# Rebalancing the row-sort schedule inside the attention loop, with tidying of helpers and names across the attention, edge and ends phases

A Trainium2 kernel in raw Bass, reviewed for correctness before it was run.

## The reference

~~~python
import numpy as np
import jax
import jax.numpy as jnp
def _softmax(x, axis=-1):
    return jax.nn.softmax(x, axis=axis)
def _gelu(x):
    return jax.nn.gelu(x, approximate=True)
def _silu(x):
    return jax.nn.silu(x)
def _sigmoid(x):
    return jax.nn.sigmoid(x)
def _layernorm(x, axis=-1, eps=1e-05):
    m = jnp.mean(x, axis=axis, keepdims=True)
    v = jnp.var(x, axis=axis, keepdims=True)
    return (x - m) / jnp.sqrt(v + eps)
def _scatter_add(tgt, idx, src, axis=0):
    return tgt.at[idx].add(src)
def _segment_sum(src, seg, n):
    return jax.ops.segment_sum(src, seg, n)
kernel_name = 'mk_metaformer_d1_conv_nhwc256_r2_6b6798'
def setup_inputs(seed: int=0):
    np.random.seed(seed)
    _w = jnp.asarray
    def _rec_inputs():
        import jax
        import jax.numpy as jnp
        _gk = jax.random.key(seed)
        x = -0.000125 + 0.9999 * jax.random.normal(jax.random.fold_in(_gk, 1), (32, 32, 32, 128), jnp.float32)
        return x
    x = _rec_inputs()
    def _L0_conv_setup():
        import jax, jax.numpy as jnp
        import numpy as np
        M, H, W, D = (32, 32, 32, 128)
        WH, WW = (8, 8)
        SH, SW = (4, 4)
        NH = 8
        NEG = -1000000000.0
        NW = H // WH * (W // WW)
        WS = WH * WW
        def _window_partition(x):
            m, d = (x.shape[0], x.shape[-1])
            x = x.reshape(m, H // WH, WH, W // WW, WW, d)
            x = x.transpose(0, 1, 3, 2, 4, 5)
            return x.reshape(m * NW, WS, d)
        def _window_reverse(x):
            d = x.shape[-1]
            m = x.shape[0] // NW
            x = x.reshape(m, H // WH, W // WW, WH, WW, d)
            x = x.transpose(0, 1, 3, 2, 4, 5)
            return x.reshape(m, H, W, d)
        def _shift_mask():
            img = np.zeros((H, W), np.int32)
            cnt = 0
            for hs in (slice(0, -WH), slice(-WH, -SH), slice(-SH, None)):
                for ws_ in (slice(0, -WW), slice(-WW, -SW), slice(-SW, None)):
                    img[hs, ws_] = cnt
                    cnt += 1
            mw = img.reshape(H // WH, WH, W // WW, WW).transpose(0, 2, 1, 3).reshape(NW, WS)
            diff = mw[:, None, :] - mw[:, :, None]
            return jnp.asarray(np.where(diff != 0, NEG, 0.0).astype(np.float32))
        def _mhsa(x, w_qkv, b_qkv, w_o, b_o, mask):
            B, S, _ = x.shape
            hd = D // NH
            qkv = x @ w_qkv + b_qkv
            q, k, v = jnp.split(qkv, 3, axis=-1)
            q = q.reshape(B, S, NH, hd)
            k = k.reshape(B, S, NH, hd)
            v = v.reshape(B, S, NH, hd)
            scores = jnp.einsum('bqhd,bkhd->bhqk', q, k) / jnp.sqrt(jnp.float32(hd))
            if mask is not None:
                scores = scores + mask[:, None, :, :]
            attn = jax.nn.softmax(scores, axis=-1)
            out = jnp.einsum('bhqk,bkhd->bqhd', attn, v).reshape(B, S, D)
            return out @ w_o + b_o
        key = jax.random.key(seed)
        ks = jax.random.split(key, 4)
        return {'x': jax.random.normal(ks[0], (M, H, W, D), jnp.float32), 'w_qkv': 0.02 * jax.random.normal(ks[1], (D, 3 * D), jnp.float32), 'b_qkv': jnp.zeros((3 * D,), jnp.float32), 'w_o': 0.02 * jax.random.normal(ks[2], (D, D), jnp.float32), 'b_o': jnp.zeros((D,), jnp.float32)}
    _L0_conv_all = _L0_conv_setup()
    _L0_conv_in = {k: v for k, v in _L0_conv_all.items() if k in ('w_qkv', 'b_qkv', 'w_o', 'b_o')}
    del _L0_conv_all
    def _L0_ffn_setup():
        import jax, jax.numpy as jnp
        import numpy as np
        B, N, D = (16, 2048, 128)
        NUM_EXPERTS, TOP_K, HEADS = (4, 2, 4)
        N_EDGES = 524288
        LN_EPS = 1e-05
        def _layernorm(x, g, b):
            mu = x.mean(-1, keepdims=True)
            var = ((x - mu) ** 2).mean(-1, keepdims=True)
            return (x - mu) * jax.lax.rsqrt(var + LN_EPS) * g + b
        def _forward(x, edge_index, W_gat, att_src, att_dst, b_gat, ln_gamma, ln_beta, W1, b1, W2, b2):
            Bc, Nc, Dc = x.shape
            M = Bc * Nc
            x_flat = x.reshape(M, Dc)
            h = (x_flat @ W_gat).reshape(M, HEADS, NUM_EXPERTS)
            loops = jnp.arange(M, dtype=edge_index.dtype)
            src = jnp.concatenate([edge_index[0], loops])
            dst = jnp.concatenate([edge_index[1], loops])
            a_src = (h * att_src).sum(-1)
            a_dst = (h * att_dst).sum(-1)
            e = jax.nn.leaky_relu(a_src[src] + a_dst[dst], negative_slope=0.2)
            e_max = jax.ops.segment_max(e, dst, num_segments=M)
            ee = jnp.exp(e - e_max[dst])
            denom = jax.ops.segment_sum(ee, dst, num_segments=M)
            alpha = ee / (denom[dst] + 1e-16)
            msg = h[src] * alpha[:, :, None]
            agg = jax.ops.segment_sum(msg, dst, num_segments=M).reshape(M, HEADS * NUM_EXPERTS) + b_gat
            scores = _layernorm(agg, ln_gamma, ln_beta).reshape(M, HEADS, NUM_EXPERTS).mean(1)
            scores = scores.reshape(Bc, Nc, NUM_EXPERTS)
            topk_s, topk_i = jax.lax.top_k(scores, TOP_K)
            w = jax.nn.softmax(topk_s, axis=-1)
            out = jnp.zeros_like(x)
            for ei in range(NUM_EXPERTS):
                g = jnp.where(topk_i == ei, w, 0.0).sum(-1)
                hh = jax.nn.gelu(x @ W1[ei] + b1[ei], approximate=False)
                out = out + g[..., None] * (hh @ W2[ei] + b2[ei])
            return out
        key = jax.random.key(seed)
        ks = jax.random.split(key, 8)
        s = 0.05
        return {'x': jax.random.normal(ks[0], (B, N, D), jnp.float32), 'W_gat': jax.random.normal(ks[1], (D, HEADS * NUM_EXPERTS), jnp.float32) * s, 'att_src': jax.random.normal(ks[2], (HEADS, NUM_EXPERTS), jnp.float32) * s, 'att_dst': jax.random.normal(ks[3], (HEADS, NUM_EXPERTS), jnp.float32) * s, 'b_gat': jnp.zeros((HEADS * NUM_EXPERTS,), jnp.float32), 'ln_gamma': jnp.ones((HEADS * NUM_EXPERTS,), jnp.float32), 'ln_beta': jnp.zeros((HEADS * NUM_EXPERTS,), jnp.float32), 'W1': jax.random.normal(ks[4], (NUM_EXPERTS, D, 2 * D), jnp.float32) * s, 'b1': jnp.zeros((NUM_EXPERTS, 2 * D), jnp.float32), 'W2': jax.random.normal(ks[5], (NUM_EXPERTS, 2 * D, D), jnp.float32) * s, 'b2': jnp.zeros((NUM_EXPERTS, D), jnp.float32), 'edge_index': jax.random.randint(ks[6], (2, N_EDGES), 0, B * N, jnp.int32)}
    _L0_ffn_all = _L0_ffn_setup()
    _L0_ffn_in = {k: v for k, v in _L0_ffn_all.items() if k in ('W_gat', 'att_src', 'att_dst', 'b_gat', 'ln_gamma', 'ln_beta', 'W1', 'b1', 'W2', 'b2', 'edge_index')}
    del _L0_ffn_all
    return {'x': x, 'L0_conv_w_qkv': _L0_conv_in['w_qkv'], 'L0_conv_b_qkv': _L0_conv_in['b_qkv'], 'L0_conv_w_o': _L0_conv_in['w_o'], 'L0_conv_b_o': _L0_conv_in['b_o'], 'L0_ffn_W_gat': _L0_ffn_in['W_gat'], 'L0_ffn_att_src': _L0_ffn_in['att_src'], 'L0_ffn_att_dst': _L0_ffn_in['att_dst'], 'L0_ffn_b_gat': _L0_ffn_in['b_gat'], 'L0_ffn_ln_gamma': _L0_ffn_in['ln_gamma'], 'L0_ffn_ln_beta': _L0_ffn_in['ln_beta'], 'L0_ffn_W1': _L0_ffn_in['W1'], 'L0_ffn_b1': _L0_ffn_in['b1'], 'L0_ffn_W2': _L0_ffn_in['W2'], 'L0_ffn_b2': _L0_ffn_in['b2'], 'L0_ffn_edge_index': _L0_ffn_in['edge_index']}
def reference(x, L0_conv_w_qkv, L0_conv_b_qkv, L0_conv_w_o, L0_conv_b_o, L0_ffn_W_gat, L0_ffn_att_src, L0_ffn_att_dst, L0_ffn_b_gat, L0_ffn_ln_gamma, L0_ffn_ln_beta, L0_ffn_W1, L0_ffn_b1, L0_ffn_W2, L0_ffn_b2, L0_ffn_edge_index):
    import jax
    import jax.numpy as jnp
    def _L0_conv_ref(x, w_qkv, b_qkv, w_o, b_o):
        import jax, jax.numpy as jnp
        import numpy as np
        M, H, W, D = (32, 32, 32, 128)
        WH, WW = (8, 8)
        SH, SW = (4, 4)
        NH = 8
        NEG = -1000000000.0
        NW = H // WH * (W // WW)
        WS = WH * WW
        def _window_partition(x):
            m, d = (x.shape[0], x.shape[-1])
            x = x.reshape(m, H // WH, WH, W // WW, WW, d)
            x = x.transpose(0, 1, 3, 2, 4, 5)
            return x.reshape(m * NW, WS, d)
        def _window_reverse(x):
            d = x.shape[-1]
            m = x.shape[0] // NW
            x = x.reshape(m, H // WH, W // WW, WH, WW, d)
            x = x.transpose(0, 1, 3, 2, 4, 5)
            return x.reshape(m, H, W, d)
        def _shift_mask():
            img = np.zeros((H, W), np.int32)
            cnt = 0
            for hs in (slice(0, -WH), slice(-WH, -SH), slice(-SH, None)):
                for ws_ in (slice(0, -WW), slice(-WW, -SW), slice(-SW, None)):
                    img[hs, ws_] = cnt
                    cnt += 1
            mw = img.reshape(H // WH, WH, W // WW, WW).transpose(0, 2, 1, 3).reshape(NW, WS)
            diff = mw[:, None, :] - mw[:, :, None]
            return jnp.asarray(np.where(diff != 0, NEG, 0.0).astype(np.float32))
        def _mhsa(x, w_qkv, b_qkv, w_o, b_o, mask):
            B, S, _ = x.shape
            hd = D // NH
            qkv = x @ w_qkv + b_qkv
            q, k, v = jnp.split(qkv, 3, axis=-1)
            q = q.reshape(B, S, NH, hd)
            k = k.reshape(B, S, NH, hd)
            v = v.reshape(B, S, NH, hd)
            scores = jnp.einsum('bqhd,bkhd->bhqk', q, k) / jnp.sqrt(jnp.float32(hd))
            if mask is not None:
                scores = scores + mask[:, None, :, :]
            attn = jax.nn.softmax(scores, axis=-1)
            out = jnp.einsum('bhqk,bkhd->bqhd', attn, v).reshape(B, S, D)
            return out @ w_o + b_o
        m = x.shape[0]
        y = _mhsa(_window_partition(x), w_qkv, b_qkv, w_o, b_o, None)
        y = _window_reverse(y)
        ys = jnp.roll(y, shift=(-SH, -SW), axis=(1, 2))
        mask = jnp.broadcast_to(_shift_mask()[None], (m, NW, WS, WS)).reshape(m * NW, WS, WS)
        ys = _mhsa(_window_partition(ys), w_qkv, b_qkv, w_o, b_o, mask)
        ys = _window_reverse(ys)
        return jnp.roll(ys, shift=(SH, SW), axis=(1, 2))
    def _L0_ffn_ref(x, W_gat, att_src, att_dst, b_gat, ln_gamma, ln_beta, W1, b1, W2, b2, edge_index):
        import jax, jax.numpy as jnp
        import numpy as np
        B, N, D = (16, 2048, 128)
        NUM_EXPERTS, TOP_K, HEADS = (4, 2, 4)
        N_EDGES = 524288
        LN_EPS = 1e-05
        def _layernorm(x, g, b):
            mu = x.mean(-1, keepdims=True)
            var = ((x - mu) ** 2).mean(-1, keepdims=True)
            return (x - mu) * jax.lax.rsqrt(var + LN_EPS) * g + b
        def _forward(x, edge_index, W_gat, att_src, att_dst, b_gat, ln_gamma, ln_beta, W1, b1, W2, b2):
            Bc, Nc, Dc = x.shape
            M = Bc * Nc
            x_flat = x.reshape(M, Dc)
            h = (x_flat @ W_gat).reshape(M, HEADS, NUM_EXPERTS)
            loops = jnp.arange(M, dtype=edge_index.dtype)
            src = jnp.concatenate([edge_index[0], loops])
            dst = jnp.concatenate([edge_index[1], loops])
            a_src = (h * att_src).sum(-1)
            a_dst = (h * att_dst).sum(-1)
            e = jax.nn.leaky_relu(a_src[src] + a_dst[dst], negative_slope=0.2)
            e_max = jax.ops.segment_max(e, dst, num_segments=M)
            ee = jnp.exp(e - e_max[dst])
            denom = jax.ops.segment_sum(ee, dst, num_segments=M)
            alpha = ee / (denom[dst] + 1e-16)
            msg = h[src] * alpha[:, :, None]
            agg = jax.ops.segment_sum(msg, dst, num_segments=M).reshape(M, HEADS * NUM_EXPERTS) + b_gat
            scores = _layernorm(agg, ln_gamma, ln_beta).reshape(M, HEADS, NUM_EXPERTS).mean(1)
            scores = scores.reshape(Bc, Nc, NUM_EXPERTS)
            topk_s, topk_i = jax.lax.top_k(scores, TOP_K)
            w = jax.nn.softmax(topk_s, axis=-1)
            out = jnp.zeros_like(x)
            for ei in range(NUM_EXPERTS):
                g = jnp.where(topk_i == ei, w, 0.0).sum(-1)
                hh = jax.nn.gelu(x @ W1[ei] + b1[ei], approximate=False)
                out = out + g[..., None] * (hh @ W2[ei] + b2[ei])
            return out
        return _forward(x, edge_index, W_gat, att_src, att_dst, b_gat, ln_gamma, ln_beta, W1, b1, W2, b2)
    def _gn(v, G=32, eps=1e-05):
        B_, H_, W_, C_ = v.shape
        g = v.reshape(B_, H_, W_, G, C_ // G)
        m = jnp.mean(g, axis=(1, 2, 4), keepdims=True)
        s = jnp.var(g, axis=(1, 2, 4), keepdims=True)
        return ((g - m) / jnp.sqrt(s + eps)).reshape(v.shape)
    def _ln_c(v, eps=1e-06):
        m = jnp.mean(v, axis=-1, keepdims=True)
        s = jnp.var(v, axis=-1, keepdims=True)
        return (v - m) / jnp.sqrt(s + eps)
    def _ln_t(v, eps=1e-05):
        m = jnp.mean(v, axis=-1, keepdims=True)
        s = jnp.var(v, axis=-1, keepdims=True)
        return (v - m) / jnp.sqrt(s + eps)
    def _to_tokens(v):
        B_, H_, W_, C_ = v.shape
        return v.reshape(B_, H_ * W_, C_)
    def _from_tokens(t, like):
        return t.reshape(like.shape)
    x = x + _L0_conv_ref(_ln_c(x), L0_conv_w_qkv, L0_conv_b_qkv, L0_conv_w_o, L0_conv_b_o)
    t = _to_tokens(x)
    t = t + _L0_ffn_ref(_ln_t(t), L0_ffn_W_gat, L0_ffn_att_src, L0_ffn_att_dst, L0_ffn_b_gat, L0_ffn_ln_gamma, L0_ffn_ln_beta, L0_ffn_W1, L0_ffn_b1, L0_ffn_W2, L0_ffn_b2, L0_ffn_edge_index)
    x = _from_tokens(t, x)
    return x
_drawn_inputs = setup_inputs
def setup_inputs(seed=0):
    import zlib
    import numpy as np
    out = dict(_drawn_inputs(seed))
    spreads = {'L0_conv_b_qkv': (0.0, 0.1),
     'L0_conv_b_o': (0.0, 0.1),
     'L0_ffn_b_gat': (0.0, 0.1),
     'L0_ffn_ln_gamma': (1.0, 0.2),
     'L0_ffn_ln_beta': (0.0, 0.1),
     'L0_ffn_b1': (0.0, 0.1),
     'L0_ffn_b2': (0.0, 0.1)}
    factors = {'L0_conv_w_qkv': 2.95, 'L0_ffn_att_dst': 3.839}
    for name, (base, spread) in spreads.items():
        noise = np.random.default_rng([zlib.crc32(name.encode()), seed]).standard_normal(out[name].shape)
        drawn = base * np.exp(spread * noise) if base else spread * noise
        out[name] = jnp.asarray(drawn.astype(out[name].dtype))
    for name, factor in factors.items():
        out[name] = (out[name] * factor).astype(out[name].dtype)
    return out
~~~

## The kernel before

This version passed the check below.

Parts that the change does not touch are left out, as marked.

~~~python
from contextlib import ExitStack
import concourse.bass as bass
from concourse import mybir
F32 = mybir.dt.float32
I32 = mybir.dt.int32
BF16 = mybir.dt.bfloat16
ALU = mybir.AluOpType
ACT = mybir.ActivationFunctionType
AX_X = mybir.AxisListType.X
P = 128
BANK = 512
NODES = 32768
EDGES = 524288
NODE_BITS = 15
SORTED = EDGES + NODES
ROWS = SORTED // P
KEY_BASE = (1 << 23) >> NODE_BITS
def pair_views(tile, bit, direction):
    if direction is None:
        v = tile.rearrange("p (o b i) -> p o b i", b=2, i=1 << bit)
        return [(v[:, :, 0, :], v[:, :, 1, :])]
    hi, lo = max(bit, direction), min(bit, direction)
# ... lines 23 to 26 left out
COLS = EDGES // P
COL_BITS = COLS.bit_length() - 1
PART_BITS = P.bit_length() - 1
LEVELS = COL_BITS + PART_BITS
LOOP_ROWS = NODES // COLS
LOOPS_AT = P - 32
UCOLS = NODES // P
UPPER_BITS = UCOLS.bit_length() - 1
# ... lines 35 to 58 left out
def row_sort(dve, keys, sign, s_dst, s_src, s_piece):
    PIECE = COLS // 4
# ... lines 61 to 103 left out
ROW_SORTED = (1 + len(row_network())) % 2
def sort_partitions(nc, keys, sign, sorted_keys):
    network = partition_network()
    with ExitStack() as ctx:
        def sb(name, shape, dt):
            return ctx.enter_context(nc.sbuf_tensor("sort_" + name, shape, dt))
        def sem(name):
            return ctx.enter_context(nc.semaphore("sort_" + name))
# ... lines 112 to 116 left out
        banks = [ctx.enter_context(nc.psum_tensor(f"sort_bank{i}", [P, BANK], F32)) for i in range(8)]
# ... lines 118 to 126 left out
        class Walk:
# ... lines 128 to 134 left out
            def dst(self):
                return self.tiles[1 - self.at]
            def halves(self, i):
                n = self.src().shape[1]
                near = network[max(i - 1, 0)][0] == "turn" or network[min(i + 1, len(network) - 1)][0] == "turn"
# ... lines 140 to 229 left out
        def _(dve):
# ... lines 231 to 236 left out
            rows = loops[LOOPS_AT:P, :].bitcast(I32)
            dve.tensor_scalar(rows, rows, float(NODES), float(KEY_BASE), ALU.min, ALU.add).then_inc(s_loops, 1)
            dve.wait_ge(s_loops, 1)
            dve.tensor_scalar(rows, rows, NODE_BITS, None, ALU.logical_shift_left).then_inc(s_loops, 1)
            dve.wait_ge(s_loops, 2)
            for i, step, w in walk():
                src, dst = w.src(), w.dst()
                if step[0] in ("compare", "negate"):
                    for h, (lo, hi) in enumerate(w.halves(i)):
                        if i > 0 and network[i - 1][0] == "turn":
                            all_banks = hi == src.shape[1]
                            dve.wait_ge(s_out_a, w.out_a - (0 if all_banks else 4))
                            dve.wait_ge(s_out_v, w.out_v)
                        if step[0] == "negate":
# ... lines 251 to 279 left out
IMAGES = 32
SIDE = 32
TOKENS = SIDE * SIDE
TILES = TOKENS // P
WIN = 8
WTOK = WIN * WIN
WGRID = SIDE // WIN
SHIFT = 4
PAD = SIDE + SHIFT
HEADS = 8
HDIM = P // HEADS
PAIRS = WGRID * WGRID // 2
GROUPS = HEADS // 2
VW = 2 * (HDIM + 1)
GHEADS = 4
GDIM = 16
NROW = GDIM + 2 * GHEADS
RING_S = 4
RING_K = 4
NEG = -1.0e9
SCALE = HDIM ** -0.5
EPS_LN = 1e-6
EPS_TOKEN = 1e-5
# ... lines 303 to 317 left out
def attention(nc, x, w_qkv, b_qkv, w_o, b_o, w_gat, att_src, att_dst, edge_index, keys, sign,
              x2_out, tnT_out, node_rows):
    with ExitStack() as ctx:
        def sb(name, shape, dt=F32):
            return ctx.enter_context(nc.sbuf_tensor("attn_" + name, shape, dt))
        def ps(name):
            return ctx.enter_context(nc.psum_tensor("attn_" + name, [P, BANK], F32))
        def sem(name):
            return ctx.enter_context(nc.semaphore("attn_" + name))
# ... lines 327 to 356 left out
        S = [[sb(f"S{s}{i}", [P, HEADS, WTOK]) for i in range(RING_S)] for s in range(2)]
# ... lines 358 to 388 left out
        YC, ZC = 2 + WGRID, 4
# ... lines 390 to 405 left out
        TASKS = [("Ap0", 1), ("Bp0", 3), ("Av0", 0), ("Bv0", 2),
# ... lines 407 to 413 left out
        NAMES = [name for name, _ in TASKS]
        LAG = dict(TASKS)
        LAG.update(A=0, B=2)
        LAST_LAG = 4
        SLOT_TASKS = [4, 4, 2, 4, 3, 2, 4, 4]
# ... lines 419 to 452 left out
        STREAM = {"A": 0, "B": 1}
        block = ctx.enter_context(nc.Block())
        @block.sync
        def _(sp):
# ... lines 457 to 459 left out
            sp.dma_start(bias[:, 0:3], b_qkv.rearrange("(c p) -> p c", p=P),
                         allow_slow_non_contiguous=True).then_inc(s_w, 16)
            sp.dma_start(bias[:, 3:4], b_o.rearrange("(p o) -> p o", o=1), allow_slow_non_contiguous=True).then_inc(s_w, 16)
            sp.dma_start(attv[:, 0, :], att_src.rearrange("(o h) e -> o (h e)", o=1).to_broadcast([P, GDIM])).then_inc(s_w, 16)
            sp.dma_start(attv[:, 1, :], att_dst.rearrange("(o h) e -> o (h e)", o=1).to_broadcast([P, GDIM])).then_inc(s_w, 16)
# ... lines 465 to 492 left out
        def _(pool):
# ... lines 494 to 502 left out
            for s in range(2):
                pool.wait_ge(s_c, 4 + 2 * s)
                pool.memset(vx[s][0:WTOK, :, :, HDIM:HDIM + 1], 1.0).then_inc(s_c, 1)
                pool.wait_ge(s_c, 5 + 2 * s)
                pool.memset(vx[s][WTOK:P, :, :, VW - 1:VW], 1.0).then_inc(s_c, 1)
            pool.wait_ge(s_c, 8)
            pool.iota(hmi[:, 0, :], pattern=[[0, HEADS]], base=0, channel_multiplier=1).then_inc(s_c, 1)
            pool.wait_ge(s_c, 9)
            pool.iota(hmi[:, 1, :], pattern=[[1, HEADS]], base=0, channel_multiplier=0).then_inc(s_c, 1)
            pool.wait_ge(s_c, 10)
            pool.iota(mi[:, 0, :], pattern=[[0, WTOK]], base=0, channel_multiplier=1).then_inc(s_c, 1)
            pool.wait_ge(s_c, 11)
            pool.iota(mi[:, 1, :], pattern=[[1, WTOK]], base=0, channel_multiplier=0).then_inc(s_c, 1)
            pool.wait_ge(s_c, 12)
            pool.iota(signi[:, :], pattern=[[0, PART_BITS]], base=0, channel_multiplier=1).then_inc(s_c, 1)
            def masked_keys(s, n, lag, j):
# ... lines 519 to 525 left out
                k = kT[st][h][:, w * WTOK:(w + 2) * WTOK].rearrange("p (w k) -> p w k", w=2)
                shape = [P, 2, HEADS, WTOK]
                pool.tensor_tensor(km[st][:, j % RING_K], k.unsqueeze(2).to_broadcast(shape),
                                   hm[:, :].unsqueeze(1).unsqueeze(3).to_broadcast(shape), ALU.mult).then_inc(s_km[st], 1)
            def wrap(m):
# ... lines 531 to 540 left out
                for a in range(WGRID):
                    r = a * WIN + SHIFT
                    pool.tensor_copy(ywin[:, a, :, :].rearrange("p b (h c) -> p h b c", h=WIN),
                                     ypad[:, r:r + WIN, SHIFT:PAD].rearrange("p h (b c) -> p h b c", b=WGRID)
                                     ).then_inc(s_roll[0], 1)
# ... lines 546 to 556 left out
            MASKING = [[3], [4], [5], [6], [7], [], [8, 9], [10]]
# ... lines 558 to 570 left out
        def _(act):
# ... lines 572 to 577 left out
            def queries_or_keys(n, task):
                st, h, m = STREAM[task[0]], int(task[2]), n - LAG[task]
                t = take(n, task)
                if not first(m):
                    used = s_sc if task[1] == "q" else s_km
                    act.wait_ge(used[st], (m - 1) * PAIRS + 4 * h + 4)
                dst, col = ((qT, 0), (kT, 1))[task[1] == "k"]
                act.activation(dst[st][h][:, :], t[:, :], ACT.Identity, bias=bias[:, col:col + 1]).then_inc(s_free[bank_of(task)], 1)
            def values(n, task):
# ... lines 587 to 591 left out
                src = t[:, :].rearrange("p (w g d) -> p w g d", w=PAIRS, g=GROUPS)
                act.activation(vx[st][0:WTOK, w, :, 0:HDIM], src[0:WTOK], ACT.Copy)
                act.activation(vx[st][WTOK:P, w, :, HDIM + 1:VW - 1], src[WTOK:P], ACT.Copy).then_inc(s_free[bank_of(task)], 1)
            def attended(n, task):
                act.activation(attT[STREAM[task[0]]][:, :], take(n, task)[:, :], ACT.Identity, bias=bias[:, 2:3]
# ... lines 597 to 610 left out
            def tokens(n, task):
                m, i, b = n - LAG[task], int(task[2]), bank_of(task)
                t = take(n, task)
                if i == 0 and not first(m):
                    act.wait_ge(s_tst, 16 * m)
                act.activation(tnT[:, i * BANK:(i + 1) * BANK], t[:, :], ACT.Copy).then_inc(s_free[b], 1)
                act.wait_ge(s_free[b], count(n, task))
                act.sem_inc(s_ct, 1)
            def image(n, task):
                i, b = int(task[2]), bank_of(task)
                t = take(n, task)
                for a in range(2):
                    src = t[:, a * 256:(a + 1) * 256].rearrange("p (h b c) -> p h b c", h=WIN, b=WGRID)
                    out = wmaj[:, 2 * i + a, :, :].rearrange("p b (h c) -> p h b c", h=WIN)
                    last = act.activation(out, src, ACT.Copy)
                last.then_inc(s_free[b], 1)
            KINDS = {"Aq": queries_or_keys, "Ak": queries_or_keys, "Bq": queries_or_keys, "Bk": queries_or_keys,
# ... lines 628 to 641 left out
                        if not (isinstance(k, int) and first(m) and i < 2):
                            act.wait_ge(s_pv, k * PAIRS + i - 1)
                        act.activation(pT[st][i % 2][:, :, :], turn_bank[st][:, :].rearrange("p (g q) -> p g q", g=GROUPS),
                                       ACT.Copy).then_inc(s_pte[st], 1)
                    for task in slot_tasks(j):
                        if task[:2] in KINDS and active(task, n):
                            KINDS[task[:2]](n, task)
            steps(act, body)
        @block.tensor
        def _(pe):
            pe.wait_ge(s_w, 16 * 7)
            pe.wait_ge(s_c, 8)
            def take(n, task):
                b = bank_of(task)
                before = count(n, task) - 1
                if not (isinstance(before, int) and before == 0):
                    pe.wait_ge(s_free[b], before)
                return misc[b]
            def source(task):
                m, t = task[0], task
                return wmaj if m == "A" else ywin
            def wait_source(n, task):
                m = n - LAG[task]
                if task[0] == "A":
                    for i in range(2):
                        pe.wait_ge(s_free[bank_of(f"FT{i}")], done(f"FT{i}", m))
                else:
                    pe.wait_ge(s_roll[0], YC * m + YC)
            def queries_or_keys(n, task):
                h = int(task[2])
                t = take(n, task)
                if h == 0:
                    wait_source(n, task)
                w = wqkv[:, 0:P] if task[1] == "q" else wqkv[:, P:2 * P]
                return pe.matmul(t[:, :], w, source(task)[:, 2 * h:2 * h + 2].rearrange("p a b k -> p (a b k)"), start=True, stop=True)
            def values(n, task):
                h = int(task[2])
                t = take(n, task)
                wv = wqkv[:, 2 * P:3 * P].rearrange("p (g e d) -> p e g d", g=GROUPS, e=2)
                for i in range(PAIRS):
                    a, b = divmod(PAIRS * h + i, WGRID)
                    for e in range(2):
                        last = pe.matmul(t[e * WTOK:(e + 1) * WTOK, i * WTOK:(i + 1) * WTOK], source(task)[:, a, b, :], wv[:, e],
                                         start=True, stop=True)
                return last
            def attended(n, task):
                st, h = STREAM[task[0]], int(task[2])
                t = take(n, task)
                k = n - LAG[task] + LAG[task[0]]
                pe.wait_ge(s_nrm, k * PAIRS + 4 * h + 4)
                for i in range(PAIRS // 2):
                    last = pe.transpose(t[:, i * P:(i + 1) * P], att[h][:, i, st, :], ident[:, :])
                return last
            def projected(n, task):
                t = take(n, task)
                turned = f"{task[0]}o{task[2]}"
                pe.wait_ge(s_free[bank_of(turned)], done(turned, n - LAG[task]))
                return pe.matmul(t[:, :], wo[:, :], attT[STREAM[task[0]]][:, :], start=True, stop=True)
            def result(n, task):
                i = int(task[2])
                t = take(n, task)
# ... lines 703 to 714 left out
            def graph_features(n, task):
                t = take(n, task)
                pe.wait_ge(s_ct, 2 * (n - LAG[task]) + 2)
                for k in range(TILES):
                    last = pe.matmul(t[:, k * GDIM:(k + 1) * GDIM], tnT[:, k * P:(k + 1) * P], wgat[:, :], start=True, stop=True)
                return last
            KINDS = {"Aq": queries_or_keys, "Ak": queries_or_keys, "Bq": queries_or_keys, "Bk": queries_or_keys,
                     "Av": values, "Bv": values, "Ao": attended, "Bo": attended, "Ap": projected, "Bp": projected,
                     "CT": tiles, "FT": tiles, "CZ": result, "CH": graph_features}
            def scores(n, s, j):
# ... lines 725 to 730 left out
                for e in range(2):
                    w = (2 * j + e) % PAIRS
                    last = pe.matmul(score_bank[st][e * WTOK:(e + 1) * WTOK, :], qT[st][h][:, w * WTOK:(w + 1) * WTOK],
                                     km[st][:, j % RING_K, e].rearrange("p h k -> p (h k)"), start=True, stop=True)
                last.then_inc(s_sc[st], 1)
            def turn(n, s, j):
# ... lines 737 to 744 left out
            def weigh(n, j):
                if j >= 2 or not first(n):
                    pe.wait_ge(s_nrm, n * PAIRS + j - 1)
                for s in streams(n):
# ... lines 749 to 753 left out
                    for g in range(GROUPS):
                        for e in range(2):
                            c = st * GROUPS * VW + g * VW
                            last = pe.matmul(out_bank[j % 2][e * WTOK:(e + 1) * WTOK, c:c + VW],
                                             pT[st][j % 2][:, g, e * WTOK:(e + 1) * WTOK], vx[st][:, 2 * j + e, g, :],
                                             start=True, stop=True)
                last.then_inc(s_pv, 1)
            def body(n):
# ... lines 762 to 775 left out
        def _(dve):
# ... lines 777 to 781 left out
                dve.wait_ge(s_cv, cv[0])
            link(dve.tensor_scalar(hmi[:, 0, :], hmi[:, 0, :], 4, None, ALU.logical_shift_right))
            link(dve.tensor_tensor(hm[:, :], hmi[:, 0, :], hmi[:, 1, :], ALU.is_equal))
            link(dve.tensor_tensor(mi[:, 1, :], mi[:, 0, :], mi[:, 1, :], ALU.bitwise_xor))
            link(dve.tensor_scalar(mi[:, 2, :], mi[:, 1, :], 5, 1, ALU.logical_shift_right, ALU.bitwise_and))
            link(dve.tensor_scalar(mi[:, 3, :], mi[:, 1, :], 2, 1, ALU.logical_shift_right, ALU.bitwise_and))
            link(dve.tensor_scalar(mi[:, 0, :], mi[:, 0, :], 6, None, ALU.logical_shift_right))
            link(dve.tensor_tensor(mi[:, 3, :], mi[:, 3, :], mi[:, 0, :], ALU.mult))
            link(dve.tensor_tensor(mi[:, 0, :], mi[:, 2, :], mi[:, 3, :], ALU.max))
            big = NEG / SCALE
            link(dve.tensor_scalar(masks[:, 0, :], mi[:, 3, :], big, None, ALU.mult))
            link(dve.tensor_scalar(masks[:, 1, :], mi[:, 2, :], big, None, ALU.mult))
            link(dve.tensor_scalar(masks[:, 2, :], mi[:, 0, :], big, None, ALU.mult))
            for b in range(PART_BITS):
                last = dve.tensor_scalar(signi[:, b:b + 1], signi[:, b:b + 1], b, 1, ALU.logical_shift_right, ALU.bitwise_and)
            link(last)
            link(dve.tensor_scalar(sign[:, :], signi[:, :], -2.0, 1.0, ALU.mult, ALU.add))
            sorting = row_sort(dve, keys, sign, s_dst, s_src, s_piece)
            SORTING = [1, 2, 1, 0, 1, 2, 1, 0]
            def mask_of(j):
                row, right = j // 2 == WGRID - 1, j % 2 == 1
                return {(False, False): None, (False, True): 0, (True, False): 1, (True, True): 2}[(row, right)]
            def moments(ch, k, src, eps_col):
                for j in range(TILES):
                    last = dve.bn_stats(st6[k][:, j, :], src[:, j, :])
                ch.link(dve, last)
                for j in range(TILES):
                    last = dve.bn_aggr(mv[k][:, j, :], st6[k][:, j, :])
                ch.link(dve, last)
                v, h, y, t = (nw[k][:, i, :] for i in range(4))
                ch.link(dve, dve.tensor_scalar(v, mv[k][:, :, 1], eps[:, eps_col:eps_col + 1], None, ALU.add))
                ch.link(dve, dve.tensor_scalar(h.bitcast(I32), v.bitcast(I32), 1, None, ALU.logical_shift_right))
                ch.link(dve, dve.tensor_scalar(y.bitcast(I32), h.bitcast(I32), -1.0, float(0x5F3759DF), ALU.mult, ALU.add))
                for _ in range(4):
                    ch.link(dve, dve.tensor_tensor(t, y, y, ALU.mult))
                    ch.link(dve, dve.scalar_tensor_tensor(out=h, in0=t, scalar=-0.5, in1=v, op0=ALU.mult, op1=ALU.mult))
                    ch.link(dve, dve.scalar_tensor_tensor(out=y, in0=h, scalar=1.5, in1=y, op0=ALU.add, op1=ALU.mult))
# ... lines 819 to 877 left out
            def b_values(n, h):
# ... lines 879 to 883 left out
                src = misc[b][:, :].rearrange("p (w g d) -> p w g d", w=PAIRS, g=GROUPS)
                dve.tensor_copy(vx[1][0:WTOK, w, :, 0:HDIM], src[0:WTOK])
                dve.tensor_copy(vx[1][WTOK:P, w, :, HDIM + 1:VW - 1], src[WTOK:P]).then_inc(s_free[b], 1)
            def normalised_output(n, j):
                on = streams(n)
# ... lines 889 to 902 left out
            def less_maximum(n, j):
                full = [P, HEADS, WTOK]
                src = {}
                for s in streams(n):
# ... lines 907 to 912 left out
                    if s == "B":
                        if j == 0:
                            ch_m.start(m)
                        if mask_of(j) is not None:
                            ch_m.link(dve, dve.tensor_tensor(t, src[s], masks[:, mask_of(j), :].unsqueeze(1).to_broadcast(full), ALU.add))
                            src[s] = t
# ... lines 919 to 926 left out
            def body(n):
                for j in range(PAIRS):
# ... lines 929 to 931 left out
                    less_maximum(n, j)
                    for _ in range(SORTING[j]):
                        next(sorting, None)
                    if j == 0 and active("CT0", n):
# ... lines 936 to 952 left out
CHUNKS = 64
TC = ROWS // CHUNKS
HC = EDGES // P // CHUNKS
EXPERTS = 4
HIDDEN = 256
HB = HIDDEN // P
UNIT = NODES // CHUNKS
UTILES = UNIT // P
LOW = -1.0e38
HI = NODES // P
MCH, LCH, ACH = 0, GHEADS, 2 * GHEADS
RING = 8
def edges(nc, sorted_keys, node_rows, edge_index, tnT, W1, b1, W2, b2, state_rows, expert_out, last_state, first_start, hist_out):
    with ExitStack() as ctx:
        def sb(name, shape, dt=F32):
            return ctx.enter_context(nc.sbuf_tensor("edge_" + name, shape, dt))
        def ps(name):
            return ctx.enter_context(nc.psum_tensor("edge_" + name, [P, BANK], F32))
        def sem(name):
            return ctx.enter_context(nc.semaphore("edge_" + name))
# ... lines 973 to 986 left out
        G = [sb(f"G{b}", [P, TC, NROW]) for b in range(2)]
        O = [sb(f"O{b}", [P, TC + 1, NROW]) for b in range(2)]
# ... lines 989 to 1006 left out
        b2r = sb("b2r", [P, EXPERTS * P])
        xt = [sb(f"xt{b}", [P, UNIT]) for b in range(2)]
        hid = sb("hid", [P, EXPERTS * HB, UNIT])
        yo = [sb(f"yo{b}", [P, UTILES, EXPERTS * P]) for b in range(2)]
        hbank = [ps("hbank0"), ps("hbank1")]
# ... lines 1012 to 1023 left out
        s_st = [sem("s_st0"), sem("s_st1")]
        s_dx = [sem("s_dx0"), sem("s_dx1")]
        s_dxr = sem("s_dxr")
        s_oh = sem("s_oh")
        s_ohp = sem("s_ohp")
        s_hs = sem("s_hs")
        s_xt = [sem("s_xt0"), sem("s_xt1")]
        s_l1 = sem("s_l1")
        s_ge = sem("s_ge")
        s_l2 = sem("s_l2")
        s_y = sem("s_y")
        s_yst = [sem("s_yst0"), sem("s_yst1")]
        s_end = sem("s_end")
        s_passed = sem("s_passed")
        keys_prev = sorted_keys[0:SORTED, :].rearrange("(p r) o -> p (r o)", p=P)
        keys_here = sorted_keys[1:1 + SORTED, :].rearrange("(p r) o -> p (r o)", p=P)
        raw_dst = edge_index[1, :].rearrange("(p c) -> p c", p=P)
        st_rows = state_rows[0:SORTED, :].rearrange("(p r) d -> p r d", p=P)
        halves = NODES // CHUNKS
        per_img = 1024 // UNIT
        def chunks(eng, body):
            body(0, 0)
            body(1, 0)
            with eng.Fori(1, CHUNKS // 2 - 1) as i:
                for b in range(2):
                    body(b, i)
            for b in range(2):
                body(b, CHUNKS // 2 - 1)
        def first_of(b, i, n=1):
            return isinstance(i, int) and 2 * i + b < n
        def last_of(b, i, n=1):
            return isinstance(i, int) and 2 * i + b >= CHUNKS - n
        block = ctx.enter_context(nc.Block())
        @block.sync
        def _(sp):
            sp.dma_start(w1[:, :, :], W1.rearrange("e p f -> p e f")).then_inc(s_w, 16)
            sp.dma_start(w2[:, :, :, :].rearrange("p e h d -> p (e h) d"), W2.rearrange("e (h p) d -> p (e h) d", p=P)).then_inc(s_w, 16)
            sp.dma_start(b1c[:, :], b1.rearrange("e (h p) -> p (e h)", p=P), allow_slow_non_contiguous=True).then_inc(s_w, 16)
            sp.dma_start(b2r[:, :], b2.rearrange("(o e) d -> o (e d)", o=1).to_broadcast([P, EXPERTS * P])).then_inc(s_w, 16)
            def load_keys(b, c):
# ... lines 1064 to 1067 left out
            def load_x(b, i):
                sp.dma_start(xt[b][:, :], tnT[i][:, b * UNIT:(b + 1) * UNIT]).then_inc(s_xt[b], 16)
            load_keys(0, 0)
            load_keys(1, 1)
# ... lines 1072 to 1091 left out
            sp.dma_start(first_start, fmin[:, :]).then_inc(s_end, 16)
            sp.wait_ge(s_hs, CHUNKS)
            sp.dma_start(hist_out, hist[:, :]).then_inc(s_end, 16)
            sp.wait_ge(s_end, 48)
            for b in range(2):
                sp.wait_ge(s_st[b], 16 * CHUNKS // 2)
                sp.wait_ge(s_yst[b], 16 * CHUNKS // 2)
        @block.gpsimd
        def _(pool):
# ... lines 1101 to 1129 left out
        def _(pe):
            pe.wait_ge(s_w, 64)
            def body(b, i):
# ... lines 1133 to 1140 left out
                for k in range(EXPERTS * HB):
                    if k >= 2 or not first_of(b, i):
                        pe.wait_ge(s_ge, c * EXPERTS * HB + k - 1)
                    pe.matmul(hbank[k % 2][:, :], w1[:, k // HB, (k % HB) * P:(k % HB + 1) * P], xt[b][:, :],
                              start=True, stop=True).then_inc(s_l1, 1)
                pe.wait_ge(s_ge, (c + 1) * EXPERTS * HB)
                for t in range(UTILES):
                    if t >= 2 or not first_of(b, i):
                        pe.wait_ge(s_y, c * UTILES + t - 1)
                    for x in range(EXPERTS):
                        for h in range(HB):
                            last = pe.matmul(ybank[t % 2][:, x * P:(x + 1) * P], hid[:, x * HB + h, t * P:(t + 1) * P],
                                             w2[:, x, h, :], start=(h == 0), stop=(h == HB - 1))
                    last.then_inc(s_l2, 1)
            chunks(pe, body)
        @block.vector
        def _(dve):
            s_step = sem("s_step")
            per = {}
            class Steps:
                k = 0
            st = Steps()
            def link(ins, at):
                ins.then_inc(s_step, 1)
                st.k += 1
                dve.wait_ge(s_step, at + st.k)
            dve.wait_ge(s_c, 2)
            dve.wait_ge(s_w, 64)
            dve.tensor_copy(pos[:, :], posi[:, :])
            dve.tensor_copy(iob[:, :], io[:, :])
            dve.memset(hist[:, :], 0.0)
            dve.memset(fmin[:, :], 0.0)
            dve.memset(base[:, :], float(-ROWS))
            dve.memset(O[1][:, TC, MCH:LCH], LOW)
            dve.memset(O[1][:, TC, LCH:], 0.0).then_inc(s_cv, 1)
            dve.wait_ge(s_cv, 1)
            def decode(b, i, at):
# ... lines 1178 to 1184 left out
                dve.tensor_tensor(start[b][:, :], dst[:, 0, :], dst[:, 1, :], ALU.not_equal)
                dve.tensor_scalar(low[:, :], key[b][:, 1, :], NODES - 1, None, ALU.bitwise_and)
                link(dve.tensor_scalar(node[:, :], dst[:, 1, :], float(KEY_BASE), None, ALU.subtract), at)
                dve.tensor_scalar(keep[b][:, :], start[b][:, :], -1.0, 1.0, ALU.mult, ALU.add)
# ... lines 1189 to 1198 left out
            def math(b, i, at):
# ... lines 1200 to 1208 left out
                def by_head(t):
                    return t.rearrange("p t h -> p h t")
                bc = [P, GHEADS, TC]
                dve.tensor_copy(o[:, 0, :], before[:, TC, :])
                link(dve.tensor_tensor(adm[:, :, :], by_head(g[:, :, G2:]), start[b][:, :].unsqueeze(1).to_broadcast(bc), ALU.mult), at)
                for h in range(GHEADS):
                    init = ad0[:, G2 + h:G2 + h + 1] if first_of(b, i) else adp[1 - b][:, h, TC - 1:TC]
                    last = dve.tensor_tensor_scan(adp[b][:, h, :], keep[b][:, :], adm[:, h, :], init, ALU.mult, ALU.add)
                link(last, at)
# ... lines 1218 to 1223 left out
                link(dve.tensor_tensor(w[:, 0], by_head(o[:, 0:TC, MCH:LCH]), by_head(o[:, 1:, MCH:LCH]), ALU.subtract), at)
                dve.scalar_tensor_tensor(out=w[:, 0], in0=w[:, 0], scalar=0.0, in1=neg[b][:, :].unsqueeze(1).to_broadcast(bc),
                                         op0=ALU.min, op1=ALU.add).then_inc(s_lo, 1)
                dve.wait_ge(s_ex, c + 1)
# ... lines 1228 to 1258 left out
            D, M = 6, 7
            C = 2
# ... lines 1261 to 1276 left out
EH = GDIM // GHEADS
VCH = NROW - LCH
def ends(nc, state_rows, last_state, first_start, hist_in, end_rows):
    with ExitStack() as ctx:
        def sb(name, shape, dt=F32):
            return ctx.enter_context(nc.sbuf_tensor("ends_" + name, shape, dt))
        def sem(name):
            return ctx.enter_context(nc.semaphore("ends_" + name))
# ... lines 1285 to 1293 left out
        endi = sb("endi", [P, HI], I32)
        ls = sb("ls", [P, NROW])
        fs = sb("fs", [P, 1])
        nost = sb("nost", [P, 1])
        x3 = sb("x3", [P, 3, VCH])
        xt = sb("xt", [VCH, 3, P])
        M = sb("M", [VCH, P + 1])
        V = sb("V", [VCH, P + 1])
        w2 = sb("w2", [VCH, 2, P])
        car = sb("car", [P, 2, VCH])
        old = sb("old", [P, NROW])
        new = sb("new", [P, NROW])
        mm = sb("mm", [P, VCH])
        mo = sb("mo", [P, VCH])
        wc = sb("wc", [P, 2, VCH])
        has = sb("has", [P, 1])
        ri = sb("ri", [P, 2], I32)
        rf = sb("rf", [P, 4])
        bp = ctx.enter_context(nc.psum_tensor("bp", [P, BANK], F32))
        bt = ctx.enter_context(nc.psum_tensor("bt", [P, BANK], F32))
        bx = ctx.enter_context(nc.psum_tensor("bx", [P, BANK], F32))
        bc = ctx.enter_context(nc.psum_tensor("bc", [P, BANK], F32))
        s_in = sem("s_in")
        s_c = sem("s_c")
        s_step = sem("s_step")
        s_pe = sem("s_pe")
        s_act = sem("s_act")
        s_z = sem("s_z")
        s_old = sem("s_old")
        s_new = sem("s_new")
        s_out = sem("s_out")
        mark = {}
        block = ctx.enter_context(nc.Block())
        @block.vector
        def _(dve):
            n = [0]
            def link(ins, name=None):
                ins.then_inc(s_step, 1)
                n[0] += 1
                dve.wait_ge(s_step, n[0])
                mark[name] = n[0]
            dve.wait_ge(s_c, 7)
            dve.wait_ge(s_in, 48)
            dve.tensor_scalar(nost[:, :], fs[:, :], 0.0, LOW, ALU.is_lt, ALU.mult)
            dve.tensor_copy(x3[:, 0, 0:GHEADS], ls[:, MCH:LCH])
            dve.tensor_copy(x3[:, 0, GHEADS:].rearrange("p (h e) -> p h e", e=EH), ls[:, MCH:LCH].unsqueeze(2).to_broadcast([P, GHEADS, EH]))
            link(dve.tensor_copy(x3[:, 1, :], ls[:, LCH:]))
            link(dve.tensor_copy(x3[:, 2, :], nost[:, :].to_broadcast([P, VCH])), "x3")
            dve.tensor_scalar(rf[:, 0:1], fs[:, :], float(ROWS - 1), None, ALU.add)
            link(dve.tensor_scalar(has[:, :], fs[:, :], float(-ROWS), None, ALU.is_gt))
            dve.tensor_copy(rf[:, 1:2], ri[:, 0:1])
            link(dve.tensor_copy(rf[:, 2:3], ri[:, 1:2]))
            link(dve.tensor_tensor(rf[:, 0:1], rf[:, 0:1], rf[:, 1:2], ALU.add))
            link(dve.tensor_tensor(rf[:, 0:1], rf[:, 0:1], rf[:, 2:3], ALU.subtract))
            link(dve.scalar_tensor_tensor(out=rf[:, 3:4], in0=rf[:, 0:1], scalar=has[:, 0:1], in1=rf[:, 2:3], op0=ALU.mult, op1=ALU.add))
            link(dve.tensor_copy(ri[:, 0:1], rf[:, 3:4]), "row")
            dve.wait_ge(s_pe, 1)
            link(dve.tensor_copy(tot[:, :], bt[:, 0:HI]))
            link(dve.tensor_tensor_scan(pref[:, :], tot[:, :], zero[:, :], 0.0, ALU.add, ALU.add))
            link(dve.tensor_tensor(pref[:, :], pref[:, :], tot[:, :], ALU.subtract))
            link(dve.tensor_tensor(pref[:, :], bp[:, 0:HI], pref[:, :], ALU.add))
            link(dve.tensor_copy(rowf[:, :], rowi[:, :]))
            link(dve.tensor_tensor(pref[:, :], pref[:, :], rowf[:, :], ALU.add))
            link(dve.tensor_copy(endi[:, :], pref[:, :]), "ends")
            dve.wait_ge(s_pe, 2)
            link(dve.tensor_copy(xt[:, :, :], bx[0:VCH, 0:3 * P].rearrange("p (a b) -> p a b", a=3)))
            dve.memset(M[:, 0:1], LOW)
            link(dve.memset(V[:, 0:1], 0.0))
# ... lines 1362 to 1368 left out
            dve.wait_ge(s_pe, 3)
            link(dve.tensor_copy(car[:, :, :], bc[:, 0:2 * VCH].rearrange("p (a b) -> p a b", a=2)))
            dve.wait_ge(s_old, 16)
            dve.tensor_copy(mo[:, 0:GHEADS], old[:, MCH:LCH])
# ... lines 1373 to 1382 left out
        def _(sp):
# ... lines 1384 to 1387 left out
            sp.dma_start(state_rows[SORTED:SORTED + P, :], zero[:, 0:NROW]).then_inc(s_z, 16)
            sp.wait_ge(s_step, mark["ends"])
            sp.dma_start(end_rows, endi[:, :]).then_inc(s_out, 16)
            sp.wait_ge(s_out, 16)
            sp.wait_ge(s_new, 16)
        @block.gpsimd
        def _(pool):
# ... lines 1395 to 1403 left out
            pool.iota(ri[:, 1:2], pattern=[[0, 1]], base=SORTED, channel_multiplier=1).then_inc(s_c, 1)
            pool.wait_ge(s_step, mark["row"])
            pool.wait_ge(s_z, 16)
            pool.indirect_dma_start(old[:, :], None, state_rows, bass.IndirectOffsetOnAxis(ap=ri[:, 0:1], axis=0)).then_inc(s_old, 16)
            pool.wait_ge(s_step, mark["new"])
            pool.indirect_dma_start(state_rows, bass.IndirectOffsetOnAxis(ap=ri[:, 0:1], axis=0), new[:, :], None).then_inc(s_new, 16)
        @block.tensor
        def _(pe):
            pe.wait_ge(s_c, 7)
            pe.wait_ge(s_in, 48)
            pe.matmul(bp[:, 0:HI], tri[:, :], hist[:, :], start=True, stop=True)
            pe.matmul(bt[:, 0:HI], ones[:, :], hist[:, :], start=True, stop=True).then_inc(s_pe, 1)
            pe.wait_ge(s_step, mark["x3"])
            for k in range(3):
                last = pe.transpose(bx[0:VCH, k * P:(k + 1) * P], x3[:, k, :], ident[:, :])
            last.then_inc(s_pe, 1)
            pe.wait_ge(s_step, mark["V"])
            pe.transpose(bc[:, 0:VCH], M[:, 0:P], ident[0:VCH, 0:VCH])
            pe.transpose(bc[:, VCH:2 * VCH], V[:, 0:P], ident[0:VCH, 0:VCH]).then_inc(s_pe, 1)
        @block.scalar
        def _(act):
            act.wait_ge(s_step, mark["w2"])
            act.activation(w2[:, :, :], w2[:, :, :], ACT.Exp).then_inc(s_act, 1)
            act.wait_ge(s_step, mark["wc"])
            act.activation(wc[:, :, :], wc[:, :, :], ACT.Exp).then_inc(s_act, 1)
def combine(nc, state_rows, end_rows, expert_out, x2_rows, b_gat, gamma, beta, out):
    BATCH = 8
    BT = BATCH * TILES
    BUFS = 4
    BATCHES = IMAGES // BATCH
    ROUNDS = BATCH // BUFS
    BY_VECTOR = 2
    with ExitStack() as ctx:
        def sb(name, shape, dt=F32):
            return ctx.enter_context(nc.sbuf_tensor("comb_" + name, shape, dt))
        def sem(name):
            return ctx.enter_context(nc.semaphore("comb_" + name))
# ... lines 1441 to 1541 left out
        def _(dve):
            LINKS = 47
            SUMS = BATCH * (EXPERTS - 1)
# ... lines 1545 to 1626 left out
def window_attention_graph_experts(nc, x, w_qkv, b_qkv, w_o, b_o, w_gat, att_src, att_dst, b_gat,
                                   gamma, beta, w1, b1, w2, b2, edge_index, out):
    def dram(name, shape, dt=F32):
        return nc.dram_tensor(name, shape, dt, kind="Internal").ap()
# ... lines 1631 to 1640 left out
    with ExitStack() as ctx:
        keys = [ctx.enter_context(nc.sbuf_tensor(f"keys{i}", [P, COLS], F32)) for i in range(2)]
        sign = ctx.enter_context(nc.sbuf_tensor("sign", [P, PART_BITS], F32))
# ... lines 1644 to 1650 left out
INPUTS = ["x", "L0_conv_w_qkv", "L0_conv_b_qkv", "L0_conv_w_o", "L0_conv_b_o", "L0_ffn_W_gat", "L0_ffn_att_src",
          "L0_ffn_att_dst", "L0_ffn_b_gat", "L0_ffn_ln_gamma", "L0_ffn_ln_beta", "L0_ffn_W1", "L0_ffn_b1",
          "L0_ffn_W2", "L0_ffn_b2", "L0_ffn_edge_index"]
def kernel(**inputs):
# ... lines 1655 to 1659 left out
    for name in INPUTS:
        a = np.ascontiguousarray(inputs[name])
        arrays["in_" + name] = a
        args.append(nc.dram_tensor("in_" + name, a.shape, mybir.dt.from_np(a.dtype), kind="ExternalInput").ap())
    out = nc.dram_tensor("out", (IMAGES, TOKENS, P), F32, kind="ExternalOutput").ap()
# ... lines 1665 to 1668 left out
~~~

## The change

The Vector engine interleaves pieces of the edge-key row sort with the eight slots of each attention step. This version redistributes those pieces over the second half of the step, so that the last two slots carry none, while keeping eight pieces per step. The rest is tidying. The Tensor engine looks up its window source in a small table instead of calling a function, and unused variables go. The PSUM tensors of `ends` take the phase prefix, and `link` records a mark only when it is given a name.

~~~diff
--- before.py
+++ after.py
@@ -656,11 +656,9 @@
                 before = count(n, task) - 1
                 if not (isinstance(before, int) and before == 0):
                     pe.wait_ge(s_free[b], before)
                 return misc[b]
-            def source(task):
-                m, t = task[0], task
-                return wmaj if m == "A" else ywin
+            SOURCE = {"A": wmaj, "B": ywin}
             def wait_source(n, task):
                 m = n - LAG[task]
                 if task[0] == "A":
                     for i in range(2):
@@ -672,17 +670,17 @@
                 t = take(n, task)
                 if h == 0:
                     wait_source(n, task)
                 w = wqkv[:, 0:P] if task[1] == "q" else wqkv[:, P:2 * P]
-                return pe.matmul(t[:, :], w, source(task)[:, 2 * h:2 * h + 2].rearrange("p a b k -> p (a b k)"), start=True, stop=True)
+                return pe.matmul(t[:, :], w, SOURCE[task[0]][:, 2 * h:2 * h + 2].rearrange("p a b k -> p (a b k)"), start=True, stop=True)
             def values(n, task):
                 h = int(task[2])
                 t = take(n, task)
                 wv = wqkv[:, 2 * P:3 * P].rearrange("p (g e d) -> p e g d", g=GROUPS, e=2)
                 for i in range(PAIRS):
                     a, b = divmod(PAIRS * h + i, WGRID)
                     for e in range(2):
-                        last = pe.matmul(t[e * WTOK:(e + 1) * WTOK, i * WTOK:(i + 1) * WTOK], source(task)[:, a, b, :], wv[:, e],
+                        last = pe.matmul(t[e * WTOK:(e + 1) * WTOK, i * WTOK:(i + 1) * WTOK], SOURCE[task[0]][:, a, b, :], wv[:, e],
                                          start=True, stop=True)
                 return last
             def attended(n, task):
                 st, h = STREAM[task[0]], int(task[2])
@@ -796,9 +794,9 @@
                 last = dve.tensor_scalar(signi[:, b:b + 1], signi[:, b:b + 1], b, 1, ALU.logical_shift_right, ALU.bitwise_and)
             link(last)
             link(dve.tensor_scalar(sign[:, :], signi[:, :], -2.0, 1.0, ALU.mult, ALU.add))
             sorting = row_sort(dve, keys, sign, s_dst, s_src, s_piece)
-            SORTING = [1, 2, 1, 0, 1, 2, 1, 0]
+            SORTING = [1, 2, 1, 0, 2, 2, 0, 0]
             def mask_of(j):
                 row, right = j // 2 == WGRID - 1, j % 2 == 1
                 return {(False, False): None, (False, True): 0, (True, False): 1, (True, True): 2}[(row, right)]
             def moments(ch, k, src, eps_col):
@@ -1038,10 +1036,8 @@
         keys_prev = sorted_keys[0:SORTED, :].rearrange("(p r) o -> p (r o)", p=P)
         keys_here = sorted_keys[1:1 + SORTED, :].rearrange("(p r) o -> p (r o)", p=P)
         raw_dst = edge_index[1, :].rearrange("(p c) -> p c", p=P)
         st_rows = state_rows[0:SORTED, :].rearrange("(p r) d -> p r d", p=P)
-        halves = NODES // CHUNKS
-        per_img = 1024 // UNIT
         def chunks(eng, body):
             body(0, 0)
             body(1, 0)
             with eng.Fori(1, CHUNKS // 2 - 1) as i:
@@ -1155,9 +1151,8 @@
             chunks(pe, body)
         @block.vector
         def _(dve):
             s_step = sem("s_step")
-            per = {}
             class Steps:
                 k = 0
             st = Steps()
             def link(ins, at):
@@ -1308,12 +1303,12 @@
         wc = sb("wc", [P, 2, VCH])
         has = sb("has", [P, 1])
         ri = sb("ri", [P, 2], I32)
         rf = sb("rf", [P, 4])
-        bp = ctx.enter_context(nc.psum_tensor("bp", [P, BANK], F32))
-        bt = ctx.enter_context(nc.psum_tensor("bt", [P, BANK], F32))
-        bx = ctx.enter_context(nc.psum_tensor("bx", [P, BANK], F32))
-        bc = ctx.enter_context(nc.psum_tensor("bc", [P, BANK], F32))
+        bp = ctx.enter_context(nc.psum_tensor("ends_bp", [P, BANK], F32))
+        bt = ctx.enter_context(nc.psum_tensor("ends_bt", [P, BANK], F32))
+        bx = ctx.enter_context(nc.psum_tensor("ends_bx", [P, BANK], F32))
+        bc = ctx.enter_context(nc.psum_tensor("ends_bc", [P, BANK], F32))
         s_in = sem("s_in")
         s_c = sem("s_c")
         s_step = sem("s_step")
         s_pe = sem("s_pe")
@@ -1330,9 +1325,10 @@
             def link(ins, name=None):
                 ins.then_inc(s_step, 1)
                 n[0] += 1
                 dve.wait_ge(s_step, n[0])
-                mark[name] = n[0]
+                if name is not None:
+                    mark[name] = n[0]
             dve.wait_ge(s_c, 7)
             dve.wait_ge(s_in, 48)
             dve.tensor_scalar(nost[:, :], fs[:, :], 0.0, LOW, ALU.is_lt, ALU.mult)
             dve.tensor_copy(x3[:, 0, 0:GHEADS], ls[:, MCH:LCH])
~~~

## The check

The check is the build for the chip, then a run in the instruction-level simulator with its race detector on. The run must end, and the outputs must be finite and agree with the reference within bounds. The ways it can end:

A. it passes
B. a data race: two accesses to the same memory (SBUF, PSUM or DRAM) that nothing orders, a PSUM bank conflict among them
C. a semaphore race: a wait that different increments can meet, or an increment or clear that is not ordered with a wait and can change what the wait sees
D. deadlock or hang: instructions wait on each other for ever, whether the build finds the cycle, the simulator stops, or the run times out
E. NaN or inf turns up in an output or on the way
F. wrong values: finite, but they differ from the reference by more than the check allows
G. a read of memory that was never written or still holds another tile's data, or an access out of bounds
H. the build refuses the kernel: no space, an operand or instruction that the hardware rules do not allow, or a check of the builder such as low-precision accumulation
I. the chip stops the program with an error

## The review, before the run

**Sort schedule (highest risk).** `SORTING` goes from `[1, 2, 1, 0, 1, 2, 1, 0]` to `[1, 2, 1, 0, 2, 2, 0, 0]`. Both sum to 8. The cumulative counts after each slot were 1, 3, 4, 4, 5, 7, 8, 8 and are now 1, 3, 4, 4, 6, 8, 8, 8.

The sixth and eighth pieces of a step therefore run one slot earlier, and nothing else moves. Each trip pulls the same eight pieces in the same order from one generator through `next(sorting, None)`. Whether a trip is unrolled or sits in a loop body, the piece contents, ping-pong parity and `ROW_SORTED` are unchanged. The number of pieces left after the last trip is unchanged too.

**Order between pieces.** Two pieces now stand in one slot at positions (2,3), (5,6) and (7,8). Earlier the pairs were (2,3) and (6,7). If a piece relied on unrelated linked work between slots to be ordered after its predecessor, the new neighbours could expose a race.

The generator receives its own semaphore, `row_sort(dve, keys, sign, s_dst, s_src, s_piece)`. Any waits on it would count pieces and not slots. Two pieces in one slot were already exercised twice per step. With `PIECE = COLS // 4` there are four column pieces, so if one yield is one piece, both new pairs fall inside a network step, where outputs are disjoint. The body of `row_sort` is omitted, so this place deserves the least trust.

**Order against other engines.** In the code shown, the pieces touch `keys` and `sign`, which the attention tasks do not use. They wait on the edge loads through `s_dst` and `s_src`. Running piece 6 of the first step one slot earlier could hang only if its load were issued after something that Vector does in slot 5 of that step. Piece 1 already runs in slot 0, so such a dependence is improbable.

Vector's other semaphores keep their increments and their program order. A longer slot 4 and shorter later slots shift time, not counts. Ring reuse (`RING_S`, `RING_K`) and PSUM bank release rest on counted waits such as `pe.wait_ge(s_free[b], before)`.

**`SOURCE` table.** The old function returned `wmaj` for "A" and `ywin` otherwise. The table is indexed by `task[0]`. Only `queries_or_keys` and `values` use it in the visible code, and `KINDS` sends them only Aq, Ak, Av, Bq, Bk and Bv, so no key is missing. Operands and slices are identical. `wait_source` is unchanged and is still called when `h == 0`, before the reads. A leftover call to `source` in omitted lines would be a `NameError`, but `tiles`, `result` and `graph_features` have their own operands.

**Removed names in `edges`.** `halves`, `per_img` and `per` have no visible use. `load_x` indexes `tnT[i][:, b * UNIT:(b + 1) * UNIT]` directly. `w.halves(i)` in the partition sort is a method of another object. Link counts come from constants such as `D, M = 6, 7`, not from `per`.

**PSUM names in `ends`.** Four tensors are renamed with the same shape, dtype and allocation order, hence presumably the same banks. The Python variables are unchanged. The visible SBUF names under the `ends_` prefix include no `bp`, `bt`, `bx` or `bc`, so no collision is seen.

**`mark`.** The increment, `n[0] += 1` and the wait remain unconditional, so every named value is as before. Only `mark[None]` disappears, and all visible readers use strings: "x3", "V", "w2", "wc", "row", "ends", "new".

**Numerics, shapes, uninitialised reads.** No arithmetic, view or dtype changes. The sort computes the same sequence, so outputs should be the same as those of the passing version.

Chances: A 94%, B 2%, C 0.5%, D 1%, E 0.3%, F 0.7%, G 0.3%, H 1%, I 0.2%.

Forecast: A.

## The result

The version passed the check.

## Which parts matter

Each of these was run through the same check:

- the change without its part at lines 1312 to 1334 (from `bp = ctx.enter_context(nc.psum_tensor("bp", [P, BANK], F32))`) of the kernel before: passed the check

## Why

The full version passed. Its riskiest part is the new schedule, `SORTING = [1, 2, 1, 0, 2, 2, 0, 0]`. Old and new lists both sum to 8, so each traced body asks for eight pieces. They come from one generator through `next(sorting, None)`, so the order of the pieces cannot change; only their slots can.

The cumulative counts after each slot were 1, 3, 4, 4, 5, 7, 8, 8 and are now 1, 3, 4, 4, 6, 8, 8, 8. Of the eight, the sixth moves from slot 5 to slot 4 and the eighth from slot 6 to slot 5. Both are drawn in the one Vector program and stay there, after the pieces that precede them.

What moves is their place among Vector's attention instructions. The generator is given three semaphores in `row_sort(dve, keys, sign, s_dst, s_src, s_piece)`, and in the printed code the attention tasks do not touch `keys`. Waits such as `pe.wait_ge(s_nrm, n * PAIRS + j - 1)` count attention events. A piece that runs earlier can delay such an event but does not change the count.

A list that summed to 7 would have asked for one piece fewer per traced body. Whether later code would finish the sort is not printed, and no such run is shown (not run).

The lookup `SOURCE = {"A": wmaj, "B": ywin}` returns what the old function returned. The printed callers, `queries_or_keys` and `values`, are reached through keys beginning with A or B. The order before the reads is unchanged: for `h == 0`, `queries_or_keys` still calls `wait_source(n, task)`, which waits on `s_free` or `s_roll[0]`, and `values` makes no such call in either version. Indexing by the whole `task` would have been a `KeyError` while the kernel is traced (not run).

In `ends`, four PSUM tensors only get new names. Each is `[P, BANK]` in fp32, which is one 2 KiB bank, and the number and order of allocations are unchanged.

In `link`, the guard `if name is not None:` covers only `mark[name] = n[0]`. The increment, `n[0] += 1` and `dve.wait_ge(s_step, n[0])` stay outside it. The printed readers ask for named marks such as `mark["x3"]`, so losing `mark[None]` costs nothing.

Had `n[0] += 1` slipped under the guard, unnamed links would still have incremented `s_step` while the target stood still. The waits could then have passed before the linked instruction finished, and the marks read by the other engines would have been too low (not run).

The one run with a part left out kept the old text from line 1312 to line 1334, which holds both the PSUM names and the unconditional mark. It passed as well. Neither edit was therefore needed for the pass, and the rest of the change also holds without them.

The deletions of `halves`, `per_img` and `per` are safe as far as the printed code goes: none has a printed reader, and `w.halves(i)` is a method of another object.

The evidence does not settle how the body of `row_sort` orders one piece after the last, since that body is left out. The pass shows that the new neighbours raised no race in the simulator. No run isolates the schedule, and no timing is shown, so whether the new balance is faster stays open.

## On a chip

The Trainium skill, on its page "VectorE: DVE Perf Modes", reports stale reads measured on trn2 when one Vector instruction reads what the one just before it wrote and no semaphore wait stands between them. The sixth and eighth pieces now sit closer to their predecessors, and the waits inside `row_sort` are not printed, so for a chip run this rests on the simulator's race detector alone.

## The review in hindsight

The forecast was right. The deciding step was the count: "Both sum to 8", followed by the cumulative counts, which showed that only the sixth and eighth pieces move, each by one slot, with the order kept. The check that the increment and wait in `link` "remain unconditional" closed another place where a cleanup could have altered synchronisation.

One phrase is loose. "A longer slot 4 and shorter later slots" does not match the lists: slot 5 keeps two pieces, slot 7 keeps none, and only slot 6 gets shorter. The conclusion drawn from it, that time shifts and counts do not, is unaffected. The argument that the new pairs fall inside one network step was rightly marked as conditional on one yield being one piece, and the run does not confirm that condition.

## What to carry to other kernels

When a schedule list that feeds a generator is rearranged, compare the total per trip and the cumulative count after each slot, then list exactly which pieces move and past which waits. When a bookkeeping line in a semaphore helper becomes conditional, check that the increment, the counter and the wait all stay outside the condition. For renamed tensors and deleted helpers, compare shapes, allocation order and remaining readers.
